# A change to a kernel

A Trainium2 kernel in Tile. Each change is traced through the code before it is run; then its result is given, and at the end why.

## The kernel

This version passes the check below. Lines that stand in the diff are not repeated here, as marked.

~~~python
from contextlib import ExitStack
import concourse.bass as bass
import concourse.tile as tile
from concourse import mybir
from concourse.masks import make_identity
from concourse._compat import with_exitstack
F32 = mybir.dt.float32
# ... lines 8 to 13 stand in the diff
@with_exitstack
def tile_conv_preact(
    ctx: ExitStack,
    tc: tile.TileContext,
    x: bass.AP,
    w0T: bass.AP,
    bias0: bass.AP,
    norm_w: bass.AP,
    norm_b: bass.AP,
    in_wT: bass.AP,
    conv_w: bass.AP,
    conv_b: bass.AP,
    xp_wT: bass.AP,
    dtp_wT: bass.AP,
    dtp_b: bass.AP,
    A_log: bass.AP,
    D_param: bass.AP,
    out_wT: bass.AP,
    out: bass.AP,
):
    nc = tc.nc
    B, C, N = x.shape
    DEPTH, DI, NS = A_log.shape
    DC = conv_w.shape[2]
    R = dtp_wT.shape[1]
    E = R + 2 * NS
    CB = C // P
    DB = DI // P
    NB = N // P
    T = 384
# ... lines 44 to 62 stand in the diff
    nc.gpsimd.memset(ones_mean, 1.0 / C)
    ones_col = const.tile([P, 1], F32, tag="ones_col", name="ones_col")
    nc.gpsimd.memset(ones_col, 1.0)
    eps5 = const.tile([P, 1], F32, tag="eps5", name="eps5")
    nc.gpsimd.memset(eps5, 1e-5)
    group = const.tile([P, P], F32, tag="group", name="group")
    nc.gpsimd.memset(group, 1.0 / GSIZE)
    g3 = group.rearrange("p (g k) -> p g k", k=GSIZE)
    nc.gpsimd.affine_select(
        out=g3, in_=g3, compare_op=ALU.is_ge, fill=0.0, base=0,
        pattern=[[-GSIZE, P // GSIZE], [0, GSIZE]], channel_multiplier=1,
    )
    nc.gpsimd.affine_select(
# ... lines 76 to 417 stand in the diff
    from concourse.bass_utils import run_bass_kernel_spmd
    x = np.asarray(inputs["x"])
    b, c, h, w = x.shape
    given = {
        "x": x.reshape(b, c, h * w),
        "w0T": np.asarray(inputs["L0_conv_W"]).T,
        "bias0": np.asarray(inputs["L0_conv_bias"]),
        "norm_w": np.asarray(inputs["L1_conv_norm_w"]),
        "norm_b": np.asarray(inputs["L1_conv_norm_b"]),
        "in_wT": np.asarray(inputs["L1_conv_in_proj_w"]).transpose(0, 2, 1),
        "conv_w": np.asarray(inputs["L1_conv_conv_w"]),
        "conv_b": np.asarray(inputs["L1_conv_conv_b"]),
        "xp_wT": np.asarray(inputs["L1_conv_x_proj_w"]).transpose(0, 2, 1),
        "dtp_wT": np.asarray(inputs["L1_conv_dt_proj_w"]).transpose(0, 2, 1),
        "dtp_b": np.asarray(inputs["L1_conv_dt_proj_b"]),
        "A_log": np.asarray(inputs["L1_conv_A_log"]),
        "D_param": np.asarray(inputs["L1_conv_D_param"]),
        "out_wT": np.asarray(inputs["L1_conv_out_proj_w"]).transpose(0, 2, 1),
    }
    nc = bacc.Bacc("TRN2", target_bir_lowering=False, num_devices=1)
    arrays, args = {}, []
    for name, a in given.items():
        a = np.ascontiguousarray(a)
        arrays[f"in_{name}_dram"] = a
        args.append(
            nc.dram_tensor(
                f"in_{name}_dram", a.shape, mybir.dt.from_np(a.dtype), kind="ExternalInput"
            ).ap()
        )
    out = nc.dram_tensor("out_0_dram", (b, c, h * w), F32, kind="ExternalOutput").ap()
    with tile.TileContext(nc) as tc:
        tile_conv_preact(tc, *args, out)
    r = run_bass_kernel_spmd(nc, [arrays], core_ids=[0])
    return r.results[0]["out_0_dram"].reshape(b, c, h, w)
~~~

## The check

Each version is built for the chip and then run in the instruction-level simulator with its race detector on. The run must end, and the outputs must be finite and agree with the reference within bounds. A version can fail by a data race, a semaphore race, a deadlock, NaN or inf, wrong values, a read of memory that it has not written, or a refusal by the build. The simulator fills memory that was never written with NaN and refuses most reads of bytes that still belong to an earlier tile. Tile gives a tile its slot at its first write; tiles of one tag take their slots in the order in which the code first writes them, while other ready work may be reordered; a deadlock over slots is found when the kernel is built. The race detector takes semaphore waits and drains, with what follows from them, as order. Queue order serves between TensorE's matmuls and transposes, except in the row-tile case below; on another engine it does not order a compute instruction's write after an earlier compute instruction's read, whatever the distance. It also counts as data races, when nothing orders them, two engines on one PSUM bank and 32-partition quadrant, reads included; two matmuls from different row tiles of one tiling mode into one bank and quadrant; and two Pool instructions in which different Q7 cores both read or both write the same 16 partitions, the cores being counted from each operand's start partition. A wait on an engine's compute instruction covers its earlier compute instructions. Most reads of SBUF or PSUM bytes last written under another tensor's name are refused, padding included.

## Change 1, to the kernel above

~~~diff
--- before.py
+++ after.py
@@ -8,6 +8,7 @@
 AF = mybir.ActivationFunctionType
 ALU = mybir.AluOpType
 PSUM = bass.MemoryType.PSUM
+DRAM = bass.MemoryType.DRAM
 P = 128
 GSIZE = 8
 TAKEN = -4.0
@@ -44,19 +45,33 @@
     NCH = N // T
     TB = T // P
     SW = 512
-    assert N % T == 0 and N % P == 0 and T % P == 0
+    G = 32
+    J = P // G
+    Q = NS // J
+    HQ = 2
+    H = DC - 1
+    PARTS = Q // HQ
+    STEPS = DI // G
+    HOOKS = PARTS * STEPS
+    LAG = 2
+    FRONT = 11
+    JR = 2
+    assert N % T == 0 and N % P == 0 and T % P == 0 and NS % (J * HQ) == 0
     const = ctx.enter_context(tc.tile_pool(name="const", bufs=1))
-    xpool = ctx.enter_context(tc.tile_pool(name="xpool", bufs=2))
-    small = ctx.enter_context(tc.tile_pool(name="small", bufs=4))
-    ps = ctx.enter_context(tc.tile_pool(name="ps", bufs=4, space=PSUM))
-    def psum(w, tag, name):
-        return ps.tile([P, 512], F32, tag=tag, name=name)[:, :w]
-    def load_x(b):
-        t = xpool.tile([P, CB, N], F32, tag="x", name=f"x_{b}")
-        for cb in range(CB):
-            nc.sync.dma_start(t[:, cb, :], x[b, cb * P : (cb + 1) * P, :])
+    keep = ctx.enter_context(tc.tile_pool(name="keep", bufs=2))
+    small = ctx.enter_context(tc.tile_pool(name="small", bufs=2))
+    hbm = ctx.enter_context(tc.tile_pool(name="hbm", bufs=2, space=DRAM))
+    ps = ctx.enter_context(tc.tile_pool(name="ps", bufs=2, space=PSUM))
+    ctx.enter_context(tc.manual_schedule())
+    def mm(w, name):
+        return ps.tile([P, 512], F32, tag="mm", name=name, bufs=1)[:, :w]
+    def mm0(w, name):
+        return ps.tile([P, 512], F32, tag="mm0", name=name, bufs=1)[:, :w]
+    def load_chunk(src, c, tag, name, bufs):
+        t = keep.tile([P, CB, T], F32, tag=tag, name=name, bufs=bufs)
+        nc.sync.dma_start(t, src[:, c * T : (c + 1) * T].rearrange("(k p) t -> p k t", p=P))
         return t
-    x_next = load_x(0)
+    nc.scalar.preload_act_table_set("natural_log_exp_and_others")
     ident = const.tile([P, P], F32, tag="ident", name="ident")
     make_identity(nc, ident)
     ones_mean = const.tile([P, P], F32, tag="ones_mean", name="ones_mean")
@@ -76,342 +91,598 @@
         out=g3, in_=g3, compare_op=ALU.is_ge, fill=0.0, base=GSIZE - 1,
         pattern=[[GSIZE, P // GSIZE], [0, GSIZE]], channel_multiplier=-1,
     )
+    sel = const.tile([P, G], F32, tag="sel", name="sel")
+    nc.vector.tensor_copy(sel, ident[:, 0:G])
+    for j in range(1, J):
+        nc.vector.tensor_add(sel, sel, ident[:, j * G : (j + 1) * G])
     w0_sb = const.tile([P, CB, 2 * C], F32, tag="w0", name="w0_sb")
     nc.scalar.dma_start(w0_sb, w0T.rearrange("(k p) o -> p k o", p=P))
     b_feat = const.tile([P, C], F32, tag="b_feat", name="b_feat")
     nc.scalar.dma_start(b_feat, bias0[0:C].partition_broadcast(P))
     b_pos = const.tile([P, CB], F32, tag="b_pos", name="b_pos")
     nc.scalar.dma_start(b_pos, bias0[C : 2 * C].rearrange("(k p) -> p k", p=P))
-    in_sb = const.tile([P, DEPTH, CB, 2 * DI], F32, tag="in_sb", name="in_sb")
     xp_sb = const.tile([P, DEPTH, DB, E], F32, tag="xp_sb", name="xp_sb")
     dtp_sb = const.tile([R, DEPTH, DI], F32, tag="dtp_sb", name="dtp_sb")
-    ow_sb = const.tile([P, DEPTH, DB, C], F32, tag="ow_sb", name="ow_sb")
     nw = const.tile([P, DEPTH, CB], F32, tag="nw", name="nw")
     nbias = const.tile([P, DEPTH, CB], F32, tag="nb", name="nbias")
     cw = const.tile([P, DEPTH, DB, DC], F32, tag="cw", name="cw")
     cbias = const.tile([P, DEPTH, DB], F32, tag="cbias", name="cbias")
     dtb = const.tile([P, DEPTH, DB], F32, tag="dtb", name="dtb")
     dpar = const.tile([P, DEPTH, DB], F32, tag="dpar", name="dpar")
-    A_sb = const.tile([P, DEPTH, DB, NS], F32, tag="A_sb", name="A_sb")
+    A_sb = const.tile([P, DEPTH, STEPS, Q], F32, tag="A_sb", name="A_sb")
     for d in range(DEPTH):
-        nc.scalar.dma_start(in_sb[:, d], in_wT[d].rearrange("(k p) e -> p k e", p=P))
         nc.scalar.dma_start(xp_sb[:, d], xp_wT[d].rearrange("(k p) e -> p k e", p=P))
         nc.scalar.dma_start(dtp_sb[:, d], dtp_wT[d])
-        nc.scalar.dma_start(ow_sb[:, d], out_wT[d].rearrange("(k p) c -> p k c", p=P))
         nc.scalar.dma_start(nw[:, d], norm_w[d].rearrange("(k p) -> p k", p=P))
         nc.scalar.dma_start(nbias[:, d], norm_b[d].rearrange("(k p) -> p k", p=P))
         nc.scalar.dma_start(cw[:, d], conv_w[d].rearrange("(k p) t -> p k t", p=P))
         nc.scalar.dma_start(cbias[:, d], conv_b[d].rearrange("(k p) -> p k", p=P))
         nc.scalar.dma_start(dtb[:, d], dtp_b[d].rearrange("(k p) -> p k", p=P))
         nc.scalar.dma_start(dpar[:, d], D_param[d].rearrange("(k p) -> p k", p=P))
-        nc.scalar.dma_start(A_sb[:, d], A_log[d].rearrange("(k p) s -> p k s", p=P))
+        for j in range(J):
+            nc.scalar.dma_start(
+                A_sb[j * G : (j + 1) * G, d],
+                A_log[d].rearrange("(i g) s -> g i s", g=G)[:, :, j * Q : (j + 1) * Q],
+            )
     nc.scalar.activation(A_sb, A_sb, AF.Exp)
     nc.vector.tensor_scalar(A_sb, A_sb, -1.0, None, ALU.mult)
-    h_st = const.tile([P, DEPTH, DB, NS], F32, tag="h_st", name="h_st")
-    tail = const.tile([P, DEPTH, DB, DC - 1], F32, tag="tail", name="tail")
-    def group_stats(src, name):
-        F = 384
+    dmat = const.tile([P, DEPTH, DB, P], F32, tag="dmat", name="dmat")
+    for d in range(DEPTH):
+        for k in range(DB):
+            nc.vector.tensor_scalar(dmat[:, d, k], ident, dpar[:, d, k : k + 1], None, ALU.mult)
+    h_st = const.tile([P, DEPTH, STEPS, Q], F32, tag="h_st", name="h_st")
+    tail = const.tile([P, DEPTH, CB, H], F32, tag="tail", name="tail")
+    def rsqrt_start(r, var, eps):
+        nc.scalar.activation(r, var, AF.Ln, bias=eps)
+        nc.scalar.activation(r, r, AF.Exp, scale=-0.5)
+    def rsqrt_end(r, var, eps, name):
+        t = small.tile(list(r.shape), F32, tag="newton", name=f"nt_{name}")
+        nc.vector.scalar_tensor_tensor(t, r, -0.5, r, ALU.mult, ALU.mult)
+        nc.vector.scalar_tensor_tensor(t, var, eps, t, ALU.add, ALU.mult)
+        nc.vector.scalar_tensor_tensor(r, t, 1.5, r, ALU.add, ALU.mult)
+    def group_stats(st, found, name):
         mv = small.tile([P, CB, 2], F32, tag="gn_mv", name=f"mv_{name}")
         for cb in range(CB):
-            st = small.tile([P, N // F, 6], F32, tag="gn_st", name=f"st_{name}_{cb}")
-            for i in range(N // F):
-                nc.vector.bn_stats(st[:, i, :], src[:, cb, i * F : (i + 1) * F])
-            nc.vector.bn_aggr(mv[:, cb, :], st)
-        pm = psum(CB, "mm", f"pm_{name}")
+            nc.vector.bn_aggr(mv[:, cb, :], st[:, cb])
+        yield
+        pm = mm0(CB, f"pm_{name}")
         nc.tensor.matmul(pm, group, mv[:, :, 0], start=True, stop=True)
+        yield
         mean = small.tile([P, CB], F32, tag="gn_mean", name=f"mean_{name}")
         nc.scalar.copy(mean, pm)
         q = small.tile([P, CB], F32, tag="gn_q", name=f"q_{name}")
         nc.vector.tensor_sub(q, mv[:, :, 0], mean)
         nc.vector.tensor_mul(q, q, q)
         nc.vector.tensor_add(q, q, mv[:, :, 1])
-        pv = psum(CB, "mm", f"pv_{name}")
+        yield
+        pv = mm0(CB, f"pv_{name}")
         nc.tensor.matmul(pv, group, q, start=True, stop=True)
-        rstd = small.tile([P, CB], F32, tag="gn_rstd", name=f"rstd_{name}")
-        nc.scalar.activation(rstd, pv, AF.Sqrt, bias=eps5)
-        nc.vector.reciprocal(rstd, rstd)
-        return mean, rstd
-    def spread(cols, n, name):
-        pb = psum(n * P, "mm", name)
+        yield
+        rstd = small.tile([P, CB], F32, tag="gn_rstd", name=f"rstd_{name}", bufs=4)
+        rsqrt_start(rstd, pv, eps5)
+        rsqrt_end(rstd, pv, 1e-5, name)
+        shift = small.tile([P, CB], F32, tag="gn_shift", name=f"shift_{name}", bufs=4)
+        nc.vector.scalar_tensor_tensor(shift, mean, -1.0, rstd, ALU.mult, ALU.mult)
+        found.extend((rstd, shift))
+        yield
+    def spread(cols, n, psum, name):
+        pb = psum(n * P, name)
         for j in range(n):
             nc.tensor.matmul(
                 pb[:, j * P : (j + 1) * P], cols[:, j : j + 1].to_broadcast([P, P]), ident,
                 start=True, stop=True,
             )
         return pb
-    def layer0(b, xt, stack):
-        pool = stack.enter_context(tc.tile_pool(name=f"l0_{b}", bufs=1))
-        rows = stack.enter_context(tc.tile_pool(name=f"l0r_{b}", bufs=2))
-        mean, rstd = group_stats(xt, f"a{b}")
-        xn = pool.tile([P, CB, N], F32, tag="xn", name=f"xn_{b}")
-        for cb in range(CB):
-            nc.vector.tensor_scalar(
-                xn[:, cb, :], xt[:, cb, :], mean[:, cb : cb + 1], rstd[:, cb : cb + 1],
-                ALU.subtract, ALU.mult,
-            )
-        pos = pool.tile([P, CB, N], F32, tag="pos", name=f"pos_{b}")
-        feat = pool.tile([P, NB, C], F32, tag="feat", name=f"feat_{b}")
+    def layer0(b, left):
+        st = small.tile([P, CB, NCH, 6], F32, tag="gn_st0", name=f"st0_{b}")
+        nxt = load_chunk(x[b], 0, "x", f"xs_{b}_0", 3)
+        for c in range(NCH):
+            xt = nxt
+            if c + 1 < NCH:
+                nxt = load_chunk(x[b], c + 1, "x", f"xs_{b}_{c + 1}", 3)
+            for cb in range(CB):
+                nc.vector.bn_stats(st[:, cb, c, :], xt[:, cb, :])
+            yield
+        found = []
+        nxt = load_chunk(x[b], 0, "x", f"xt_{b}_0", 3)
+        yield from group_stats(st, found, f"a{b}")
+        rstd, shift = found
+        pos = keep.tile([P, CB, N], F32, tag="pos", name=f"pos_{b}", bufs=1)
+        feat = keep.tile([P, NB, C], F32, tag="feat", name=f"feat_{b}", bufs=1)
         for c in range(NCH):
             cs = slice(c * T, (c + 1) * T)
-            for ob in range(CB):
-                pp = psum(T, "mm", f"pp_{b}_{c}_{ob}")
+            xn = nxt
+            if c + 1 < NCH:
+                nxt = load_chunk(x[b], c + 1, "x", f"xt_{b}_{c + 1}", 3)
+            for cb in range(CB):
+                nc.scalar.activation(
+                    xn[:, cb, :], xn[:, cb, :], AF.Identity,
+                    bias=shift[:, cb : cb + 1], scale=rstd[:, cb : cb + 1],
+                )
+            def project(ob):
+                pp = mm0(T, f"pp_{b}_{c}_{ob}")
                 for k in range(CB):
                     nc.tensor.matmul(
-                        pp, w0_sb[:, k, C + ob * P : C + (ob + 1) * P], xn[:, k, cs],
+                        pp, w0_sb[:, k, C + ob * P : C + (ob + 1) * P], xn[:, k, :],
                         start=(k == 0), stop=(k == CB - 1),
                     )
-                nc.scalar.activation(pos[:, ob, cs], pp, AF.Identity, bias=b_pos[:, ob : ob + 1])
-            sq = rows.tile([P, CB, T], F32, tag="sq", name=f"sq_{b}_{c}")
+                return pp
+            def features(j):
+                pf = mm0(C, f"pf_{b}_{c}_{j}")
+                for k in range(CB):
+                    nc.tensor.matmul(
+                        pf, xn[:, k, j * P : (j + 1) * P], w0_sb[:, k, 0:C],
+                        start=(k == 0), stop=(k == CB - 1),
+                    )
+                return pf
+            def keep_features(j, pf):
+                nc.vector.tensor_add(feat[:, c * TB + j, :], pf, b_feat)
+            pp = project(0)
+            yield
+            nc.scalar.activation(pos[:, 0, cs], pp, AF.Identity, bias=b_pos[:, 0:1])
+            pp = project(1)
+            yield
+            nc.scalar.activation(pos[:, 1, cs], pp, AF.Identity, bias=b_pos[:, 1:2])
+            sq = keep.tile([P, CB, T], F32, tag="x", name=f"sq_{b}_{c}", bufs=3)
             nc.scalar.activation(sq, pos[:, :, cs], AF.Square)
-            pn = psum(TB, "mm", f"pn_{b}_{c}")
+            pn = mm0(TB, f"pn_{b}_{c}")
             for j in range(TB):
                 for k in range(CB):
                     nc.tensor.matmul(
                         pn[:, j : j + 1], sq[:, k, j * P : (j + 1) * P], ones_col,
                         start=(k == 0), stop=(k == CB - 1),
                     )
+            n2 = small.tile([P, TB], F32, tag="n2", name=f"n2_{b}_{c}")
+            nc.vector.tensor_scalar(n2, pn, 1e-24, None, ALU.max)
+            pf = features(0)
+            yield
+            keep_features(0, pf)
+            pf = features(1)
             rn = small.tile([P, TB], F32, tag="rn", name=f"rn_{b}_{c}")
-            nc.vector.tensor_scalar(rn, pn, 1e-24, None, ALU.max)
-            nc.scalar.activation(rn, rn, AF.Sqrt)
-            nc.vector.reciprocal(rn, rn)
-            pb = spread(rn, TB, f"pb_{b}_{c}")
+            rsqrt_start(rn, n2, 0.0)
+            rsqrt_end(rn, n2, 0.0, f"rn_{b}_{c}")
+            yield
+            keep_features(1, pf)
+            pb = spread(rn, TB, mm0, f"pb_{b}_{c}")
             nc.vector.tensor_tensor(
                 pos[:, :, cs], pos[:, :, cs], pb.unsqueeze(1).to_broadcast([P, CB, T]), ALU.mult
             )
-            for j in range(TB):
-                t = c * TB + j
-                pf = psum(C, "mm", f"pf_{b}_{t}")
-                for k in range(CB):
-                    nc.tensor.matmul(
-                        pf, xn[:, k, t * P : (t + 1) * P], w0_sb[:, k, 0:C],
-                        start=(k == 0), stop=(k == CB - 1),
-                    )
-                nc.vector.tensor_add(feat[:, t, :], pf, b_feat)
+            pf = features(2)
+            yield
+            keep_features(2, pf)
+        x1 = hbm.tile([C, N], F32, tag="x1", name=f"x1_{b}")
+        st1 = small.tile([P, CB, NB, 6], F32, tag="gn_st1", name=f"st1_{b}")
         def similarity(t):
-            s = rows.tile([P, N], F32, tag="sim", name=f"sim_{b}_{t}")
+            s = keep.tile([P, N], F32, tag="sim", name=f"sim_{b}_{t}", bufs=1)
+            pm = None
             for c0 in range(0, N, SW):
                 w = min(SW, N - c0)
-                pm = psum(w, "mm", f"psim_{b}_{t}_{c0}")
+                if pm is not None:
+                    nc.scalar.copy(s[:, c0 - SW : c0], pm)
+                pm = mm0(w, f"psim_{b}_{t}_{c0}")
                 for k in range(CB):
                     nc.tensor.matmul(
                         pm, pos[:, k, t * P : (t + 1) * P], pos[:, k, c0 : c0 + w],
                         start=(k == 0), stop=(k == CB - 1),
                     )
-                nc.scalar.copy(s[:, c0 : c0 + w], pm)
-            return s
-        s_next = similarity(0)
+                yield s
+            nc.scalar.copy(s[:, c0:], pm)
+            yield s
+        def attend(t, r):
+            po = ps.tile([P, 512], F32, tag="po", name=f"po_{b}_{t}", bufs=1)[:, :C]
+            pt, aT = None, None
+            for m0 in range(0, NB + 8, 4):
+                if aT is not None:
+                    for m in range(aT[0], min(aT[0] + 4, NB)):
+                        nc.tensor.matmul(
+                            po, aT[1][:, m - aT[0], :], feat[:, m, :],
+                            start=(m == 0), stop=(m == NB - 1),
+                        )
+                    aT = None
+                if pt is not None:
+                    n = min(4, NB - pt[0])
+                    aT = (
+                        pt[0],
+                        keep.tile([P, 4, P], F32, tag="aT", name=f"aT_{b}_{t}_{m0}"),
+                    )
+                    nc.scalar.copy(
+                        aT[1][:, 0:n, :], pt[1].rearrange("p (m q) -> p m q", q=P)
+                    )
+                    pt = None
+                if m0 < NB:
+                    n = min(4, NB - m0)
+                    pt = (m0, mm0(n * P, f"pt_{b}_{t}_{m0}"))
+                    for m in range(n):
+                        nc.tensor.transpose(
+                            pt[1][:, m * P : (m + 1) * P], r[:, (m0 + m) * P : (m0 + m + 1) * P],
+                            ident,
+                        )
+                yield po
+        def finish(t, po, den):
+            o = keep.tile([P, C], F32, tag="o", name=f"o_{b}_{t}", bufs=1)
+            nc.vector.tensor_scalar(o, po, den, None, ALU.mult)
+            xr = keep.tile([P, CB, P], F32, tag="xr", name=f"xr_{b}_{t}")
+            ts = slice(t * P, (t + 1) * P)
+            nc.sync.dma_start(xr, x[b, :, ts].rearrange("(k p) t -> p k t", p=P))
+            yield
+            pr = mm0(C, f"pr_{b}_{t}")
+            for cb in range(CB):
+                nc.tensor.transpose(pr[:, cb * P : (cb + 1) * P], o[:, cb * P : (cb + 1) * P], ident)
+            yield
+            nc.vector.tensor_add(xr, xr, pr.rearrange("p (k q) -> p k q", q=P))
+            for cb in range(CB):
+                nc.vector.bn_stats(st1[:, cb, t, :], xr[:, cb, :])
+            nc.sync.dma_start(x1[:, ts].rearrange("(k p) t -> p k t", p=P), xr)
+            yield
+        for s in similarity(0):
+            yield
+        done = iter(())
         for t in range(NB):
-            s = s_next
-            if t + 1 < NB:
-                s_next = similarity(t + 1)
             top = small.tile([P, 16], F32, tag="top", name=f"top_{b}_{t}")
-            r = rows.tile([P, N], F32, tag="left", name=f"left_{b}_{t}")
+            r = keep.tile([P, N], F32, tag="left", name=f"left_{b}_{t}", bufs=1)
             nc.vector.max(top[:, 0:8], s)
+            next(done, None)
+            yield
             nc.vector.match_replace(r, top[:, 0:8], s, TAKEN)
+            next(done, None)
+            yield
             nc.vector.max(top[:, 8:16], r)
+            next(done, None)
+            yield
+            den = small.tile([P, 1], F32, tag="den", name=f"den_{b}_{t}")
+            nc.scalar.activation(s, s, AF.Exp)
             nc.vector.match_replace(r, top[:, 8:16], r, TAKEN)
-            den = small.tile([P, 1], F32, tag="den", name=f"den_{b}_{t}")
+            yield
             nc.scalar.activation(top, top, AF.Exp, accum_out=den)
             nc.vector.reciprocal(den, den)
-            nc.scalar.activation(s, s, AF.Exp)
             nc.vector.scalar_tensor_tensor(r, r, TAKEN, s, ALU.is_equal, ALU.mult)
-            aT = rows.tile([P, NB, P], F32, tag="aT", name=f"aT_{b}_{t}")
-            for m0 in range(0, NB, 4):
-                n = min(4, NB - m0)
-                pt = psum(n * P, "acc", f"pt_{b}_{t}_{m0}")
-                for m in range(n):
-                    nc.tensor.transpose(
-                        pt[:, m * P : (m + 1) * P], r[:, (m0 + m) * P : (m0 + m + 1) * P], ident
-                    )
-                nc.scalar.copy(
-                    aT[:, m0 : m0 + n, :], pt.rearrange("p (m q) -> p m q", q=P)
+            yield
+            ahead = similarity(t + 1) if t + 1 < NB else iter(())
+            for po in attend(t, r):
+                yield
+                got = next(ahead, None)
+                if got is not None:
+                    s = got
+                    yield
+            done = finish(t, po, den)
+        for _ in done:
+            yield
+        found = []
+        yield from group_stats(st1, found, f"b{b}")
+        left.update(x1=x1, rstd=found[0], shift=found[1])
+    def load_rep(unit, ik):
+        k, i0 = divmod(ik * JR, J)
+        for what in ("dt", "dtx"):
+            t = keep.tile([P, JR, T], F32, tag=f"{what}r", name=f"{what}r_{unit['u']}_{ik}")
+            src = unit[f"{what}_d"][k].rearrange("(i g) t -> g i t", g=G)
+            for j in range(J):
+                nc.sync.dma_start(t[j * G : (j + 1) * G], src[:, i0 : i0 + JR, :])
+            unit[f"{what}r"][ik] = t
+    def load_in(unit, half):
+        t = keep.tile([P, CB, DI], F32, tag="inw", name=f"inw_{unit['u']}_{half}", bufs=1)
+        nc.sync.dma_start(
+            t, in_wT[unit["d"]].rearrange("(k p) e -> p k e", p=P)[:, :, half * DI : (half + 1) * DI]
+        )
+        unit["inw"] = t
+    def in_proj(unit, e):
+        lo = 0 if e < DB else H
+        pe = mm(H + T - lo, f"pe_{unit['u']}_{e}")
+        for k in range(CB):
+            nc.tensor.matmul(
+                pe, unit["inw"][:, k, e % DB * P : (e % DB + 1) * P], unit["vn"][:, k, lo:],
+                start=(k == 0), stop=(k == CB - 1),
+            )
+        unit["pe"][e] = pe
+    def before(unit):
+        c, d, u = unit["c"], unit["d"], unit["u"]
+        left = unit["left"]
+        v = unit["v"]
+        if d == 0:
+            for cb in range(CB):
+                nc.scalar.activation(
+                    v[:, cb, :], v[:, cb, :], AF.Identity,
+                    bias=left["shift"][:, cb : cb + 1], scale=left["rstd"][:, cb : cb + 1],
                 )
-            po = psum(C, "acc", f"po_{b}_{t}")
-            for m in range(NB):
-                nc.tensor.matmul(po, aT[:, m, :], feat[:, m, :], start=(m == 0), stop=(m == NB - 1))
-            o = rows.tile([P, C], F32, tag="o", name=f"o_{b}_{t}")
-            nc.vector.tensor_scalar(o, po, den, None, ALU.mult)
-            pr = psum(C, "acc", f"pr_{b}_{t}")
-            for cb in range(CB):
-                nc.tensor.transpose(pr[:, cb * P : (cb + 1) * P], o[:, cb * P : (cb + 1) * P], ident)
-            xs = xt[:, :, t * P : (t + 1) * P]
-            nc.vector.tensor_add(xs, xs, pr.rearrange("p (k q) -> p k q", q=P))
-    def layer1(b, xt, stack):
-        tmp = stack.enter_context(tc.tile_pool(name=f"l1t_{b}", bufs=1))
-        keep = stack.enter_context(tc.tile_pool(name=f"l1k_{b}", bufs=2))
-        mean, rstd = group_stats(xt, f"b{b}")
-        between = {}
-        def before(c, d):
-            u = f"{b}_{c}_{d}"
-            cs = slice(c * T, (c + 1) * T)
-            if d == 0:
-                v = tmp.tile([P, CB, T], F32, tag="v", name=f"v_{u}")
-                for cb in range(CB):
-                    nc.vector.tensor_scalar(
-                        v[:, cb, :], xt[:, cb, cs], mean[:, cb : cb + 1], rstd[:, cb : cb + 1],
-                        ALU.subtract, ALU.mult,
-                    )
-            else:
-                v = between.pop(c)
-            pm = psum(T, "mm", f"lm_{u}")
+        load_in(unit, 0)
+        pm = mm(T, f"lm_{u}")
+        for k in range(CB):
+            nc.tensor.matmul(pm, ones_mean, v[:, k, :], start=(k == 0), stop=(k == CB - 1))
+        nc.vector.tensor_tensor(v, v, pm.unsqueeze(1).to_broadcast([P, CB, T]), ALU.subtract)
+        yield
+        sq = keep.tile([P, CB, H + T], F32, tag="vn", name=f"lsq_{u}")
+        nc.scalar.activation(sq[:, :, 0:T], v, AF.Square)
+        pv = mm(TB, f"lv_{u}")
+        for j in range(TB):
             for k in range(CB):
-                nc.tensor.matmul(pm, ones_mean, v[:, k, :], start=(k == 0), stop=(k == CB - 1))
-            nc.vector.tensor_tensor(
-                v, v, pm.unsqueeze(1).to_broadcast([P, CB, T]), ALU.subtract
-            )
-            sq = tmp.tile([P, CB, T], F32, tag="sq", name=f"lsq_{u}")
-            nc.scalar.activation(sq, v, AF.Square)
-            pv = psum(TB, "mm", f"lv_{u}")
-            for j in range(TB):
-                for k in range(CB):
-                    nc.tensor.matmul(
-                        pv[:, j : j + 1], sq[:, k, j * P : (j + 1) * P], ones_mean[:, 0:1],
-                        start=(k == 0), stop=(k == CB - 1),
-                    )
-            rs = small.tile([P, TB], F32, tag="ln_rs", name=f"rs_{u}")
-            nc.scalar.activation(rs, pv, AF.Sqrt, bias=eps5)
-            nc.vector.reciprocal(rs, rs)
-            pb = spread(rs, TB, f"lb_{u}")
-            nc.vector.tensor_tensor(v, v, pb.unsqueeze(1).to_broadcast([P, CB, T]), ALU.mult)
-            for k in range(CB):
-                nc.scalar.activation(
-                    sq[:, k, :], v[:, k, :], AF.Identity,
-                    bias=nbias[:, d, k : k + 1], scale=nw[:, d, k : k + 1],
+                nc.tensor.matmul(
+                    pv[:, j : j + 1], sq[:, k, j * P : (j + 1) * P], ones_mean[:, 0:1],
+                    start=(k == 0), stop=(k == CB - 1),
                 )
-            xi = tmp.tile([P, DB, DC - 1 + T], F32, tag="xi", name=f"xi_{u}")
-            xc = keep.tile([P, DB, T], F32, tag="xc", name=f"xc_{u}")
-            z = keep.tile([P, DB, T], F32, tag="z", name=f"z_{u}")
-            if c == 0:
-                nc.gpsimd.memset(xi[:, :, 0 : DC - 1], 0.0)
-            else:
-                nc.gpsimd.tensor_copy(xi[:, :, 0 : DC - 1], tail[:, d])
-            for e in range(2 * DB):
-                pe = psum(T, "mm", f"pe_{u}_{e}")
-                for k in range(CB):
-                    nc.tensor.matmul(
-                        pe, in_sb[:, d, k, e * P : (e + 1) * P], sq[:, k, :],
-                        start=(k == 0), stop=(k == CB - 1),
-                    )
-                if e < DB:
-                    nc.scalar.copy(xi[:, e, DC - 1 :], pe)
-                    nc.vector.tensor_scalar(
-                        xc[:, e, :], xi[:, e, 0:T], cw[:, d, e, 0:1], cbias[:, d, e : e + 1],
-                        ALU.mult, ALU.add,
-                    )
-                    for k in range(1, DC):
-                        nc.vector.scalar_tensor_tensor(
-                            xc[:, e, :], xi[:, e, k : k + T], cw[:, d, e, k : k + 1], xc[:, e, :],
-                            ALU.mult, ALU.add,
-                        )
-                else:
-                    nc.scalar.activation(z[:, e - DB, :], pe, AF.Silu)
-            nc.gpsimd.tensor_copy(tail[:, d], xi[:, :, T : T + DC - 1])
-            nc.scalar.activation(xc, xc, AF.Silu)
-            px = psum(T, "mm", f"px_{u}")
+        yield
+        rs = small.tile([P, TB], F32, tag="ln_rs", name=f"rs_{u}")
+        rsqrt_start(rs, pv, eps5)
+        rsqrt_end(rs, pv, 1e-5, f"rs_{u}")
+        pb = spread(rs, TB, mm, f"lb_{u}")
+        yield
+        nc.vector.tensor_tensor(v, v, pb.unsqueeze(1).to_broadcast([P, CB, T]), ALU.mult)
+        yield
+        vn = keep.tile([P, CB, H + T], F32, tag="vn", name=f"vn_{u}")
+        if c == 0:
+            nc.gpsimd.memset(vn[:, :, 0:H], 0.0)
+        else:
+            nc.scalar.copy(vn[:, :, 0:H], tail[:, d])
+        for k in range(CB):
+            nc.scalar.activation(
+                vn[:, k, H:], v[:, k, :], AF.Identity,
+                bias=nbias[:, d, k : k + 1], scale=nw[:, d, k : k + 1],
+            )
+        if c + 1 < NCH:
+            nc.scalar.copy(tail[:, d], vn[:, :, T : T + H])
+        unit["vn"] = vn
+        in_proj(unit, 0)
+        yield
+        xc = unit["xc"]
+        for e in range(DB):
+            o = keep.tile([P, T], F32, tag="xc", name=f"xc_{u}_{e}", bufs=6)
+            pe = unit["pe"][e]
+            nc.scalar.activation(
+                o, pe[:, H:], AF.Identity,
+                bias=cbias[:, d, e : e + 1], scale=cw[:, d, e, H : H + 1],
+            )
+            for k in range(H):
+                nc.vector.scalar_tensor_tensor(
+                    o, pe[:, k : k + T], cw[:, d, e, k : k + 1], o, ALU.mult, ALU.add
+                )
+            if e + 1 < DB:
+                in_proj(unit, e + 1)
+            xc.append(o)
+            yield
+        load_in(unit, 1)
+        nc.scalar.preload_act_table_set("silu_and_others")
+        for e in range(DB):
+            nc.scalar.activation(xc[e], xc[e], AF.Silu)
+        nc.scalar.preload_act_table_set("natural_log_exp_and_others")
+        px = mm(T, f"px_{u}")
+        for k in range(DB):
+            nc.tensor.matmul(
+                px[0:E, :], xp_sb[:, d, k, :], xc[k], start=(k == 0), stop=(k == DB - 1)
+            )
+        yield
+        dbl = keep.tile([E, T], F32, tag="dbl", name=f"dbl_{u}", bufs=1)
+        nc.scalar.copy(dbl, px[0:E, :])
+        bc_d = hbm.tile([2 * NS, T], F32, tag="bc_d", name=f"bc_d_{u}")
+        nc.sync.dma_start(bc_d, dbl[R:E, :])
+        pds = []
+        def step_size(k):
+            pd = mm(T, f"pd_{u}_{k}")
+            nc.tensor.matmul(
+                pd, dtp_sb[:, d, k * P : (k + 1) * P], dbl[0:R, :], start=True, stop=True
+            )
+            pds.append(pd)
+        step_size(0)
+        yield
+        nc.scalar.preload_act_table_set("softplus")
+        for k in range(DB):
+            dt = keep.tile([P, T], F32, tag="dt", name=f"dt_{u}_{k}", bufs=4)
+            nc.scalar.activation(dt, pds[k], AF.Softplus, bias=dtb[:, d, k : k + 1])
+            if k + 1 < DB:
+                step_size(k + 1)
+            dtx = keep.tile([P, T], F32, tag="dtx", name=f"dtx_{u}_{k}")
+            nc.gpsimd.tensor_mul(dtx, dt, xc[k])
+            for what, src in (("dt", dt), ("dtx", dtx)):
+                sd = hbm.tile([P, T], F32, tag=f"{what}_d", name=f"{what}_d_{u}_{k}", bufs=8)
+                nc.sync.dma_start(sd, src)
+                unit[f"{what}_d"].append(sd)
+        nc.scalar.preload_act_table_set("natural_log_exp_and_others")
+        yield
+        for i in range(2):
+            t = keep.tile([P, Q, T], F32, tag="BC", name=f"BC_{u}_{i}", bufs=3)
+            for j in range(J):
+                r0 = i * NS + j * Q
+                nc.sync.dma_start(
+                    t[j * G : (j + 1) * G].rearrange("p q t -> p (q t)"),
+                    bc_d[r0 : r0 + Q, :].rearrange("q t -> (q t)").partition_broadcast(G),
+                )
+            unit["BC"].append(t)
+            if i == 0:
+                load_rep(unit, 0)
+    def gates(unit):
+        u = unit["u"]
+        in_proj(unit, DB)
+        yield
+        for e in range(DB):
+            z = keep.tile([P, T], F32, tag="z", name=f"z_{u}_{e}", bufs=4)
+            nc.scalar.copy(z, unit["pe"][DB + e])
+            unit["z"].append(z)
+            if e + 1 < DB:
+                in_proj(unit, DB + e + 1)
+                yield
+        nc.scalar.preload_act_table_set("silu_and_others")
+        for e in range(DB):
+            nc.scalar.activation(unit["z"][e], unit["z"][e], AF.Silu)
+        nc.scalar.preload_act_table_set("natural_log_exp_and_others")
+    order = [
+        (i - d, d) for i in range(NCH + DEPTH - 1) for d in range(DEPTH) if 0 <= i - d < NCH
+    ]
+    lefts = [{} for _ in range(B)]
+    units = [
+        dict(b=b, c=c, d=d, u=f"{b}_{c}_{d}", left=lefts[b], pe={}, xc=[], BC=[], z=[], pw=[],
+             dt_d=[], dtx_d=[], dtr={}, dtxr={}, bx={}, g={}, da={}, y={})
+        for b in range(B) for c, d in order
+    ]
+    following = {(un["b"], un["c"], un["d"]): un for un in units}
+    NSTEP = len(units) * STEPS
+    def at(n):
+        return units[n // STEPS], n % STEPS, n % STEPS // J
+    def on_pool(unit, i, p):
+        if unit["b"] + 1 < B:
+            return p == PARTS - 1 or i % J == 0
+        return p == PARTS - 1 and i % J < J - 1
+    def make_bx(n):
+        if n >= NSTEP:
+            return
+        unit, i, k = at(n)
+        bx = keep.tile([P, Q, T], F32, tag="bx", name=f"bx_{n}")
+        nc.gpsimd.tensor_tensor(
+            bx, unit["BC"][0],
+            unit["dtxr"][i // JR][:, i % JR : i % JR + 1, :].to_broadcast([P, Q, T]), ALU.mult,
+        )
+        unit["bx"][i] = bx
+    def decay(m):
+        n, p = divmod(m, PARTS)
+        if n >= NSTEP:
+            return
+        unit, i, k = at(n)
+        da = ps.tile([P, HQ, 512], F32, tag="da", name=f"da_{m}")[:, :, :T]
+        for q in range(HQ):
+            s = p * HQ + q
+            nc.scalar.activation(
+                da[:, q], unit["dtr"][i // JR][:, i % JR, :], AF.Exp,
+                scale=A_sb[:, unit["d"], i, s : s + 1],
+            )
+        unit["da"][i, p] = da
+    def run_scan(m):
+        n, p = divmod(m, PARTS)
+        if n >= NSTEP:
+            return
+        unit, i, k = at(n)
+        if p == 0:
+            unit["g"][i] = keep.tile([P, Q, T], F32, tag="g", name=f"g_{n}", bufs=LAG + 2)
+        g = unit["g"][i][:, p * HQ : (p + 1) * HQ]
+        da = unit["da"][i, p]
+        h = g if on_pool(unit, i, p) else da
+        for q in range(HQ):
+            s = p * HQ + q
+            nc.vector.tensor_tensor_scan(
+                h[:, q], da[:, q], unit["bx"][i][:, s],
+                0.0 if unit["c"] == 0 else h_st[:, unit["d"], i, s : s + 1],
+                ALU.mult, ALU.add,
+            )
+        if h is da:
+            nc.vector.tensor_tensor(g, h, unit["BC"][1][:, p * HQ : (p + 1) * HQ], ALU.mult)
+    def carry(m):
+        n, p = divmod(m, PARTS)
+        if not 0 <= n < NSTEP:
+            return
+        unit, i, k = at(n)
+        if unit["c"] + 1 < NCH and not on_pool(unit, i, p):
+            nc.scalar.copy(
+                h_st[:, unit["d"], i, p * HQ : (p + 1) * HQ], unit["da"][i, p][:, :, T - 1]
+            )
+    def pool_part(n):
+        if not 0 <= n < NSTEP:
+            return
+        unit, i, k = at(n)
+        lo = [p for p in range(PARTS) if on_pool(unit, i, p)]
+        if not lo:
+            return
+        qs = slice(lo[0] * HQ, (lo[-1] + 1) * HQ)
+        g = unit["g"][i][:, qs]
+        if unit["c"] + 1 < NCH:
+            nc.gpsimd.tensor_copy(h_st[:, unit["d"], i, qs], g[:, :, T - 1])
+        nc.gpsimd.tensor_tensor(g, g, unit["BC"][1][:, qs], ALU.mult)
+    def sum_states(n):
+        if not 0 <= n < NSTEP or n % 2 == 0:
+            return
+        unit, i, k = at(n)
+        if i % J == 1:
+            unit["y"][k] = ps.tile([P, 512], F32, tag="y", name=f"y_{n}", bufs=1)[:, :T]
+            nc.tensor.matmul(
+                unit["y"][k], dmat[:, unit["d"], k], unit["xc"][k], start=True, stop=True
+            )
+        for q in range(Q):
+            for ii in (i - 1, i):
+                o = ii % J * G
+                nc.tensor.matmul(
+                    unit["y"][k][o : o + G, :], sel, unit["g"][ii][:, q],
+                    start=False, stop=True, skip_group_check=True,
+                )
+    def gate(n):
+        if not 0 <= n < NSTEP or n % J != J - 1:
+            return
+        unit, i, k = at(n)
+        nc.vector.tensor_tensor(unit["z"][k], unit["y"][k], unit["z"][k], ALU.mult)
+    def load_out(n):
+        if not 0 <= n < NSTEP or n % STEPS != STEPS - 1:
+            return
+        unit, i, k = at(n)
+        unit["ow"] = keep.tile([P, DB, C], F32, tag="ow", name=f"ow_{unit['u']}", bufs=1)
+        nc.sync.dma_start(unit["ow"], out_wT[unit["d"]].rearrange("(k p) c -> p k c", p=P))
+        if unit["d"] + 1 == DEPTH:
+            unit["res"] = load_chunk(unit["left"]["x1"], unit["c"], "x", f"xr1_{unit['u']}", 3)
+    def leave(unit):
+        b, c, d = unit["b"], unit["c"], unit["d"]
+        if d + 1 < DEPTH:
+            v = keep.tile([P, CB, T], F32, tag="v", name=f"bt_{b}_{c}")
+            following[b, c, d + 1]["v"] = v
+        for cb in range(CB):
+            pw = mm(T, f"pw_{unit['u']}_{cb}")
             for k in range(DB):
                 nc.tensor.matmul(
-                    px[0:E, :], xp_sb[:, d, k, :], xc[:, k, :], start=(k == 0), stop=(k == DB - 1)
+                    pw, unit["ow"][:, k, cb * P : (cb + 1) * P], unit["z"][k],
+                    start=(k == 0), stop=(k == DB - 1),
                 )
-            dbl = keep.tile([E, T], F32, tag="dbl", name=f"dbl_{u}")
-            nc.scalar.copy(dbl, px[0:E, :])
-            dt = keep.tile([P, DB, T], F32, tag="dt", name=f"dt_{u}")
-            dtx = keep.tile([P, DB, T], F32, tag="dtx", name=f"dtx_{u}")
-            sa = tmp.tile([P, DB, T], F32, tag="sa", name=f"sa_{u}")
-            sw = tmp.tile([P, DB, T], F32, tag="xi", name=f"sw_{u}")
-            for k in range(DB):
-                pd = psum(T, "mm", f"pd_{u}_{k}")
-                nc.tensor.matmul(
-                    pd, dtp_sb[:, d, k * P : (k + 1) * P], dbl[0:R, :], start=True, stop=True
+            yield
+            if d + 1 < DEPTH:
+                nc.scalar.copy(v[:, cb, :], pw)
+            else:
+                res = unit["res"]
+                nc.vector.tensor_add(res[:, cb, :], res[:, cb, :], pw)
+                nc.sync.dma_start(
+                    out[b, cb * P : (cb + 1) * P, c * T : (c + 1) * T], res[:, cb, :]
                 )
-                nc.scalar.activation(sa[:, k, :], pd, AF.Abs, bias=dtb[:, d, k : k + 1])
-                nc.vector.tensor_scalar(
-                    dt[:, k, :], pd, dtb[:, d, k : k + 1], 0.0, ALU.add, ALU.max
-                )
-            nc.scalar.activation(sa, sa, AF.Exp, scale=-1.0)
-            nc.vector.tensor_scalar(sw, sa, 1.0, None, ALU.add)
-            nc.scalar.activation(dtx, sw, AF.Ln)
-            nc.vector.scalar_tensor_tensor(sa, sw, -1.0, sa, ALU.add, ALU.subtract)
-            nc.gpsimd.tensor_sub(dtx, dtx, sa)
-            nc.gpsimd.tensor_add(dt, dt, dtx)
-            nc.gpsimd.tensor_mul(dtx, dt, xc)
-            return xc, z, dbl, dt, dtx
-        def scan(c, d, made, half):
-            u = f"{b}_{c}_{d}"
-            xc, z, dbl, dt, dtx = made
-            cs = slice(c * T, (c + 1) * T)
-            ys = [psum(T, "acc", f"y_{u}_{k}") for k in range(DB)]
-            for s in range(NS):
-                if s == NS // 2:
-                    half()
-                pB = psum(T, "mm", f"pB_{u}_{s}")
-                pC = psum(T, "mm", f"pC_{u}_{s}")
-                for o, pt in ((R, pB), (R + NS, pC)):
-                    nc.tensor.matmul(
-                        pt, ident[0:E, o + s : o + s + 1].to_broadcast([E, P]), dbl,
-                        start=True, stop=True,
-                    )
-                da = keep.tile([P, DB, T], F32, tag="da", name=f"da_{u}_{s}")
-                for k in range(DB):
-                    nc.scalar.activation(
-                        da[:, k, :], dt[:, k, :], AF.Exp, scale=A_sb[:, d, k, s : s + 1]
-                    )
-                h = keep.tile([P, DB, T], F32, tag="h", name=f"h_{u}_{s}")
-                nc.vector.tensor_tensor(
-                    h, dtx, pB.unsqueeze(1).to_broadcast([P, DB, T]), ALU.mult
-                )
-                for k in range(DB):
-                    nc.vector.tensor_tensor_scan(
-                        h[:, k, :], da[:, k, :], h[:, k, :],
-                        0.0 if c == 0 else h_st[:, d, k, s : s + 1], ALU.mult, ALU.add,
-                    )
-                if c + 1 < NCH:
-                    nc.gpsimd.tensor_copy(h_st[:, d, :, s], h[:, :, T - 1])
-                nc.vector.tensor_tensor(
-                    da, h, pC.unsqueeze(1).to_broadcast([P, DB, T]), ALU.mult
-                )
-                for k in range(DB):
-                    nc.tensor.matmul(ys[k], ident, da[:, k, :], start=(s == 0), stop=(s == NS - 1))
-            y = tmp.tile([P, DB, T], F32, tag="y", name=f"y_{u}")
-            for k in range(DB):
-                nc.vector.scalar_tensor_tensor(
-                    y[:, k, :], xc[:, k, :], dpar[:, d, k : k + 1], ys[k], ALU.mult, ALU.add
-                )
-            nc.vector.tensor_mul(y, y, z)
-            if d + 1 < DEPTH:
-                between[c] = keep.tile([P, CB, T], F32, tag="between", name=f"bt_{u}")
-            for cb in range(CB):
-                pw = psum(T, "mm", f"pw_{u}_{cb}")
-                for k in range(DB):
-                    nc.tensor.matmul(
-                        pw, ow_sb[:, d, k, cb * P : (cb + 1) * P], y[:, k, :],
-                        start=(k == 0), stop=(k == DB - 1),
-                    )
-                if d + 1 < DEPTH:
-                    nc.scalar.copy(between[c][:, cb, :], pw)
-                else:
-                    nc.vector.tensor_add(xt[:, cb, cs], xt[:, cb, cs], pw)
-                    nc.sync.dma_start(out[b, cb * P : (cb + 1) * P, cs], xt[:, cb, cs])
-        units = [
-            (i - d, d) for i in range(NCH + DEPTH - 1) for d in range(DEPTH) if 0 <= i - d < NCH
-        ]
-        made = {units[0]: before(*units[0])}
-        for i, unit in enumerate(units):
-            follow = units[i + 1] if i + 1 < len(units) else None
-            early = follow is not None and follow != (unit[0], unit[1] + 1)
-            def half():
-                if early:
-                    made[follow] = before(*follow)
-            scan(*unit, made.pop(unit), half)
-            if follow is not None and not early:
-                made[follow] = before(*follow)
-    for b in range(B):
-        xt = x_next
-        if b + 1 < B:
-            x_next = load_x(b + 1)
-        with ExitStack() as stack:
-            layer0(b, xt, stack)
-        with ExitStack() as stack:
-            layer1(b, xt, stack)
+    def load_v(unit):
+        if unit["d"] == 0:
+            unit["v"] = load_chunk(unit["left"]["x1"], unit["c"], "v", f"v_{unit['u']}", 2)
+    for _ in layer0(0, lefts[0]):
+        pass
+    load_v(units[0])
+    for _ in before(units[0]):
+        pass
+    load_rep(units[0], 1)
+    make_bx(0)
+    decay(0)
+    front = behind = leaving = iter(())
+    for m in range(PARTS * (NSTEP + LAG + 4)):
+        n, p = divmod(m, PARTS)
+        i = n % STEPS
+        w = n // STEPS
+        unit = units[w] if n < NSTEP else None
+        follow = units[w + 1] if w + 1 < len(units) else None
+        if m % (HOOKS * len(order)) == 0:
+            image = m // (HOOKS * len(order)) + 1
+            other = layer0(image, lefts[image]) if image < B else iter(())
+        carry(m - 1)
+        decay(m + 1)
+        run_scan(m)
+        if p == 0:
+            make_bx(n + 1)
+            pool_part(n - 1)
+            gate(n - LAG - 1)
+            load_out(n - LAG)
+        else:
+            sum_states(n - LAG)
+            if n - LAG - 1 >= 0 and (n - LAG - 1) % STEPS == STEPS - 1:
+                leaving = leave(at(n - LAG - 1)[0])
+        next(leaving, None)
+        if unit is not None:
+            if p == 1 and i % JR == JR - 1:
+                ik = i // JR + 2
+                if ik < STEPS // JR:
+                    load_rep(unit, ik)
+                elif follow is not None and ik > STEPS // JR:
+                    load_rep(follow, 1)
+            if m % HOOKS == PARTS * (LAG + 1) + 1:
+                behind = gates(unit)
+            next(behind, None)
+            if follow is not None and m % HOOKS == FRONT:
+                if follow["b"] != unit["b"]:
+                    for _ in other:
+                        pass
+                load_v(follow)
+                front = before(follow)
+            next(front, None)
+        next(other, None)
 def kernel(**inputs):
     import numpy as np
     import concourse.bacc as bacc
~~~

### Trace

1. The hunks in order.
 - Constants: `G = 32`, `HQ = 2`, `LAG = 2`, `FRONT = 11`, `JR = 2`, and the `DRAM` space.
 - Pools: `keep`, `small`, `hbm` and `ps`, plus `tc.manual_schedule()`. PSUM tags are `mm` and `mm0` (`bufs=1` each), `po`, `y` and `da`.
 - Constant tiles: `sel`, `dmat`, and `A_sb` and `h_st` relaid by state group. `tail` now holds `vn` columns.
 - `rsqrt` becomes Ln/Exp plus one Newton step. `group_stats` and `layer0` become generators.
 - `layer1` becomes `before`, `gates`, `make_bx`, `decay`, `run_scan`, `carry`, `pool_part`, `sum_states`, `gate`, `load_out` and `leave`.
 - One loop over `m` interleaves all of these with the next image's `layer0`.

2. Sizes. `project(0)` and `project(1)` give CB=2, and features 0..2 match TB=3. `z` with `bufs=4` for DB tiles fits DB=4, so STEPS=16. The `p == 0` / else split runs `sum_states` once per step only if PARTS=2, so Q=4, NS=16 and HOOKS=32. N is not printed. Taking NB=18, NCH=6 and DEPTH=2, one image has 12 units, or 384 hooks.

3. PSUM: `mm` 1, `mm0` 1, `po` 1, `y` 1, and `da` 2 × 2 banks = 4. That is 8 of 8 banks, so it fits with nothing spare.

4. SBUF at these sizes: `pos` and `feat` take 18432 bytes each, `x`, `sim`, `left` and `xc` 9216 each, `BC` 18432, `bx` 12288, `g` 24576. With the rest and the constants the sum is near 207 KB, against about 213 KB. It depends on the assumed N and shows no refusal.

5. Does a `y` group lose its partial sums? `dmat` writes all 128 partitions with `start=True`, then `sel` matmuls write `y[o:o+G]` with `start=False`. The PSUM page of the Trainium skill says that a matmul without `first_mm` adds where the bit is set, and the first matmul set all four quadrants. These are column tiles of full K=128, so no two row tiles meet. `gate` reads at m=12 of a unit, and the next `y` is first written at m=15.

6. Values. Convolution: `vn` has H leading columns, `pe` is 387 wide, and `tail` takes `vn[:, :, T : T + H]`, the last three tokens. Newton: `t=-0.5r²`, times (var+eps), plus 1.5, times r. State sum: `A_sb[jG+g, i, q]` is `A_log[32i+g, jQ+q]`, `BC` uses row `i*NS + j*Q`, and `sel` adds over j. All three agree with the old form.

7. `da` slots: `decay(m+1)` takes the slot of m-1, whose last reader `carry(m - 1)` is written just before it. `g` has four slots, and step n's readers are written by n+LAG+1.

8. Tag `mm`, one slot, has three generators.
 - `leave` writes `pw` at hook 5 and 6 and is drained at 7, ahead of `gates` in that hook.
 - `gates` holds `mm` in hooks 7–10 and reads the last tile at 11.
 - `before` starts at 11, after `next(behind, None)`, and its last `mm` read is in hook 22.
 No overlap.

9. `BC`, three slots: C of unit w+1 is first written at hook 23, over B of unit w, which `make_bx` still reads at hook 28. The SP queue then stalls until Pool catches up. The last `load_rep(unit, 7)` is issued earlier in hook 23, so Pool needs nothing behind the stall. This closes if each queue runs by itself.

10. Tag `x`: `res` comes first at m=98, while `layer0(1)` last uses `x` near m=40. No clash for a second image.

11. Tag `mm0`, `bufs=1`, has two interleaved users inside `layer0`. `attend` writes `pt = (m0, mm0(...))` and yields. The next hook runs `next(ahead, None)`, so `similarity` writes `pm = mm0(...)`. The copy of `pt` into `aT` is written only at the following `attend` step. So the first write of `pm` stands before the last read of the `pt` it must replace, and likewise `pt` 1 stands before the copy of `pm` 0.

12. Is that a cycle for image 0, run alone? PE: pt0, pm0, pt1, pm1. ACT: copy pt0, copy pm0, copy pt1. PE's pm0 waits for ACT's copy of pt0, which needs only pt0. With each engine in its own order this moves on; with one global order it would stop here.

13. For image 1 other work lies between. Hook h ends with PE's `pm`, which waits for ACT's copy of `pt` at the end of hook h+1. If hook h+1 holds the step-size segment of `before`, it writes: ACT Softplus of `pds[0]`, PE `step_size(1)`, ACT Softplus of `pds[1]`. `step_size(1)` is queued on PE behind the waiting `pm`. Softplus 1 waits for it, and ACT's copy of `pt` is queued behind Softplus 1. That is a closed ring: PE `pm` → ACT copy → Softplus 1 → PE `step_size(1)` → PE `pm`.

14. Does the alignment occur? That segment is the twelfth, at m%32 = 22. `layer0` uses 6 + 5 + 30 + 6 = 47 hooks before t=0, then 18 per t. Attend steps fall at offsets 5, 7, …, 17 and similarity steps at 6, 8, …, 16. For m=54 the offset is 7, the first copy of `pt`, directly behind `pm` 0. Later units give 3, 17, 13, 9, 5 and so on. One hook's shift would meet the reverse ring, where `pt` waits for the copy of `pm`. The alignment is hard to escape with B ≥ 2.

15. What could dissolve the ring? Only a schedule in which PE issues `step_size(1)` ahead of the waiting `pm`. The body of `manual_schedule` is not shown. Its name, and the hand-placed order of the loop, point to written order.

16. Weighing. The arithmetic, PSUM accumulation and tags `mm`, `da`, `y` and `g` close. The fault met first is the single `mm0` slot shared by `attend` and `similarity`, whose next tile is written before the previous one is read, with step 13's ring through ACT and PE. The forecast is a deadlock over slots found at build. The doubt is how much ready work the builder may still move, and B.

Verdict before the run: it deadlocks (chance of passing: 42 in 100).

### Result

The version deadlocked.

~~~text
DeadlockException: Deadlock detected!
Tile psim_1_1_0_3717 (needed by I-3718, InstMatmult from kernel.py::264) is waiting for a slot of tag 'mm0' of pool 'ps' (bufs=1); all of that tag's slots are held by pt_1_0_0_3699.
If the tiles on a line above must be live at the same time, raise bufs= for their tag or give some of them another tag.
  line 719, in kernel: with tile.TileContext(nc) as tc:
~~~

## Trying a fix

Step 11 names the fault and step 13 its ring. The message's psim_1_1_0 is the `pm` that asks for `mm0` (`bufs=1`), and pt_1_0_0 is the `pt` whose copy is written later. PSUM is full, so each copy must precede the next write. Step 9's early `BC` load, and `load_rep(unit, 0)` beside it, are the same slip.

~~~diff
--- before.py
+++ after.py
@@ -255,9 +255,6 @@
         def similarity(t):
             s = keep.tile([P, N], F32, tag="sim", name=f"sim_{b}_{t}", bufs=1)
-            pm = None
             for c0 in range(0, N, SW):
                 w = min(SW, N - c0)
-                if pm is not None:
-                    nc.scalar.copy(s[:, c0 - SW : c0], pm)
                 pm = mm0(w, f"psim_{b}_{t}_{c0}")
                 for k in range(CB):
@@ -267,36 +264,31 @@
                     )
                 yield s
-            nc.scalar.copy(s[:, c0:], pm)
-            yield s
+                nc.scalar.copy(s[:, c0 : c0 + w], pm)
+                yield s
         def attend(t, r):
             po = ps.tile([P, 512], F32, tag="po", name=f"po_{b}_{t}", bufs=1)[:, :C]
-            pt, aT = None, None
-            for m0 in range(0, NB + 8, 4):
-                if aT is not None:
-                    for m in range(aT[0], min(aT[0] + 4, NB)):
+            aT = None
+            for m0 in range(0, NB + 4, 4):
+                if m0 > 0:
+                    for m in range(m0 - 4, min(m0, NB)):
                         nc.tensor.matmul(
-                            po, aT[1][:, m - aT[0], :], feat[:, m, :],
+                            po, aT[:, m - m0 + 4, :], feat[:, m, :],
                             start=(m == 0), stop=(m == NB - 1),
                         )
-                    aT = None
-                if pt is not None:
-                    n = min(4, NB - pt[0])
-                    aT = (
-                        pt[0],
-                        keep.tile([P, 4, P], F32, tag="aT", name=f"aT_{b}_{t}_{m0}"),
-                    )
-                    nc.scalar.copy(
-                        aT[1][:, 0:n, :], pt[1].rearrange("p (m q) -> p m q", q=P)
-                    )
-                    pt = None
                 if m0 < NB:
                     n = min(4, NB - m0)
-                    pt = (m0, mm0(n * P, f"pt_{b}_{t}_{m0}"))
+                    pt = mm0(n * P, f"pt_{b}_{t}_{m0}")
                     for m in range(n):
                         nc.tensor.transpose(
-                            pt[1][:, m * P : (m + 1) * P], r[:, (m0 + m) * P : (m0 + m + 1) * P],
+                            pt[:, m * P : (m + 1) * P], r[:, (m0 + m) * P : (m0 + m + 1) * P],
                             ident,
                         )
                 yield po
+                if m0 < NB:
+                    aT = keep.tile([P, 4, P], F32, tag="aT", name=f"aT_{b}_{t}_{m0}")
+                    nc.scalar.copy(
+                        aT[:, 0:n, :], pt.rearrange("p (m q) -> p m q", q=P)
+                    )
+                    yield po
         def finish(t, po, den):
             o = keep.tile([P, C], F32, tag="o", name=f"o_{b}_{t}", bufs=1)
@@ -339,10 +331,13 @@
             yield
             ahead = similarity(t + 1) if t + 1 < NB else iter(())
-            for po in attend(t, r):
+            work = attend(t, r)
+            for po in work:
                 yield
+                next(work, None)
                 got = next(ahead, None)
                 if got is not None:
                     s = got
                     yield
+                    next(ahead, None)
             done = finish(t, po, den)
         for _ in done:
@@ -477,4 +472,8 @@
         yield
         for i in range(2):
+            if i == 1:
+                for _ in range(6):
+                    yield
+                load_rep(unit, 0)
             t = keep.tile([P, Q, T], F32, tag="BC", name=f"BC_{u}_{i}", bufs=3)
             for j in range(J):
@@ -485,6 +484,4 @@
                 )
             unit["BC"].append(t)
-            if i == 0:
-                load_rep(unit, 0)
     def gates(unit):
         u = unit["u"]
~~~

Each `mm0` tile is now read in written order before the next is written, so the PE and ACT ring has no edge left. The C load and `load_rep(unit, 0)` move from hook 23 to 29, past the readers at 28 and 26 and before `make_bx` at 30. No tile or bank is added. The risks are the six waits resting on the assumed sizes, the SBUF total, and a race or wrong value the build refusal hid. Chance of passing: 76 in 100.

The patched version passed the check.

The pass confirms that the patch cures the fault for the check, though the patched version was not run on a chip. In written order, no `mm0` tile is now written while the other generator's is unread. The `BC` and `load_rep` move was not tested alone and is not proven needed. "each copy must precede the next write" is too strong: image 0 was ordered without that.

## Why change 1 failed

A tile gets its slot at its first write, and only once the holder is released; the check states the first half and the message shows the second. A write ahead of the holder's last read still closes if that read waits for nothing behind the write. That protected image 0, whose copies had nothing of another unit ahead of them on ScalarE. Image 1 lost it through the interleaved `before`. Written order per engine is inferred from `manual_schedule()`.

On a chip. The build stops while the instructions are being ordered, so no program exists and nothing reaches a chip.

The trace in hindsight. Steps 11 and 13 decided it, and step 14 placed the ring.

Step 7 is too wide: "whose last reader `carry(m - 1)`". `carry` reads `da` only when `unit["c"] + 1 < NCH and not on_pool(unit, i, p)`. Otherwise the last reader is in `run_scan(m - 1)`, also written earlier, so the close stands.

Step 9 leaves out the `xr` loads of `finish`, which share the SP queue. With NB=18 the one at the start of t=4 is written at m=119, hook 23, behind the stalled C. VectorE reads it at m=121, ahead of the scans at m=122 and 123, and `make_bx` at hook 28 waits for those scans to free its `bx` slot. In written order that is a second ring, so "This closes" does not hold there; the message stops earlier and cannot confirm it. The patched version answers it twice. C is loaded at hook 29, and with 51 hooks before t=0 and 16 per t the `xr` loads fall at hooks 3 and 19, the last one at 14. The pass cannot tell which of the two mattered.

Step 15 is too narrow with "Only a schedule in which PE issues `step_size(1)` ahead of the waiting `pm`". A schedule in which ScalarE issues the copy of `pt` ahead of Softplus 1 would open the ring as well, since that copy needs only `pt`.

The recounts of 47, 18 (12 for the last t, where `ahead` is empty), m=54 and offsets 3, 17, 13, 9, 5 hold for the failing version. They rest on the guess NB=18, which the message fits, and step 15 on the unseen `manual_schedule`. The result settles B ≥ 2 and step 12's doubt: image 0 went through, so written order does not bind all engines as one. The space sum in step 4 stays a guess.

To carry over. When generators that share a one-slot tag are interleaved, check that every tile's last read is written before the other generator's next first write. If it is not, follow each engine's queue through whatever else is interleaved there for a ring.
